# Setup order on the Vector engine: the long-tile list is built after the first batch's membership and statistics, with its sortedness flag taken from PSUM earlier and `list_step` renumbered

A Trainium2 kernel in raw Bass, reviewed for correctness before it was run.

## The reference

~~~python
import numpy as np
import jax
import jax.numpy as jnp
def _softmax(x, axis=-1):
    return jax.nn.softmax(x, axis=axis)
def _gelu(x):
    return jax.nn.gelu(x, approximate=True)
def _silu(x):
    return jax.nn.silu(x)
def _sigmoid(x):
    return jax.nn.sigmoid(x)
def _layernorm(x, axis=-1, eps=1e-05):
    m = jnp.mean(x, axis=axis, keepdims=True)
    v = jnp.var(x, axis=axis, keepdims=True)
    return (x - m) / jnp.sqrt(v + eps)
def _scatter_add(tgt, idx, src, axis=0):
    return tgt.at[idx].add(src)
def _segment_sum(src, seg, n):
    return jax.ops.segment_sum(src, seg, n)
kernel_name = 'mk_gnn_preln_d2_gnn_r32_10fe89'
def setup_inputs(seed: int=0):
    np.random.seed(seed)
    _w = jnp.asarray
    def _rec_inputs():
        import jax
        import jax.numpy as jnp
        _gk = jax.random.key(seed)
        x = -0.000202 + 1 * jax.random.normal(jax.random.fold_in(_gk, 1), (50000, 128), jnp.float32)
        src = jax.random.randint(jax.random.fold_in(_gk, 2), (50000,), 0, 50000, jnp.int32)
        dst = jax.random.randint(jax.random.fold_in(_gk, 3), (50000,), 0, 50000, jnp.int32)
        _o = jnp.argsort(dst, stable=True)
        src = src[_o]
        dst = dst[_o]
        edge_attr_64 = 0.000135552 + 1.00015 * jax.random.normal(jax.random.fold_in(_gk, 12), (50000, 64), jnp.float32)
        return (x, src, dst, edge_attr_64)
    x, src, dst, edge_attr_64 = _rec_inputs()
    def _L0_gnn_setup():
        import jax, jax.numpy as jnp
        import numpy as np
        import math
        N, D_IN, H, C = (50000, 128, 4, 32)
        E = 25000
        key = jax.random.key(seed)
        ks = jax.random.split(key, 12)
        s = 0.05
        inp = {'x': jax.random.normal(ks[0], (N, D_IN), dtype=jnp.float32), 'edge_index': jax.random.randint(ks[1], (2, E), 0, N, dtype=jnp.int32), 'Wq': jax.random.normal(ks[2], (D_IN, H * C), dtype=jnp.float32) * s, 'bq': jax.random.normal(ks[3], (H * C,), dtype=jnp.float32) * s, 'Wk': jax.random.normal(ks[4], (D_IN, H * C), dtype=jnp.float32) * s, 'bk': jax.random.normal(ks[5], (H * C,), dtype=jnp.float32) * s, 'Wv': jax.random.normal(ks[6], (D_IN, H * C), dtype=jnp.float32) * s, 'bv': jax.random.normal(ks[7], (H * C,), dtype=jnp.float32) * s, 'Wskip': jax.random.normal(ks[8], (D_IN, H * C), dtype=jnp.float32) * s, 'bskip': jax.random.normal(ks[9], (H * C,), dtype=jnp.float32) * s}
        return inp
    _L0_gnn_all = _L0_gnn_setup()
    _L0_gnn_in = {k: v for k, v in _L0_gnn_all.items() if k in ('Wq', 'bq', 'Wk', 'bk', 'Wv', 'bv', 'Wskip', 'bskip')}
    del _L0_gnn_all
    def _L1_gnn_setup():
        import jax, jax.numpy as jnp
        import numpy as np
        N_NODES = 50000
        N_EDGES = 25000
        D_FEAT = 128
        D_EDGE = 64
        EMBED = 128
        key = jax.random.key(seed)
        ks = jax.random.split(key, 6)
        node_features = jax.random.normal(ks[0], (N_NODES, D_FEAT), dtype=jnp.float32)
        senders = jax.random.randint(ks[1], (N_EDGES,), 0, N_NODES)
        receivers = jax.random.randint(ks[2], (N_EDGES,), 0, N_NODES)
        edge_features = jax.random.normal(ks[3], (N_EDGES, D_EDGE), dtype=jnp.float32)
        W_kernel = jax.random.normal(ks[4], (D_FEAT, 2 * EMBED), dtype=jnp.float32) * (2.0 / (D_FEAT + 2 * EMBED)) ** 0.5
        W_bias = jnp.zeros((2 * EMBED,), dtype=jnp.float32)
        We_kernel = jax.random.normal(ks[5], (D_EDGE, EMBED), dtype=jnp.float32) * (2.0 / (D_EDGE + EMBED)) ** 0.5
        We_bias = jnp.zeros((EMBED,), dtype=jnp.float32)
        return dict(node_features=node_features, senders=senders, receivers=receivers, edge_features=edge_features, W_kernel=W_kernel, W_bias=W_bias, We_kernel=We_kernel, We_bias=We_bias)
    _L1_gnn_all = _L1_gnn_setup()
    _L1_gnn_in = {k: v for k, v in _L1_gnn_all.items() if k in ('W_kernel', 'W_bias', 'We_kernel', 'We_bias')}
    del _L1_gnn_all
    return {'x': x, 'src': src, 'dst': dst, 'edge_attr_64': edge_attr_64, 'L0_gnn_Wq': _L0_gnn_in['Wq'], 'L0_gnn_bq': _L0_gnn_in['bq'], 'L0_gnn_Wk': _L0_gnn_in['Wk'], 'L0_gnn_bk': _L0_gnn_in['bk'], 'L0_gnn_Wv': _L0_gnn_in['Wv'], 'L0_gnn_bv': _L0_gnn_in['bv'], 'L0_gnn_Wskip': _L0_gnn_in['Wskip'], 'L0_gnn_bskip': _L0_gnn_in['bskip'], 'L1_gnn_W_kernel': _L1_gnn_in['W_kernel'], 'L1_gnn_W_bias': _L1_gnn_in['W_bias'], 'L1_gnn_We_kernel': _L1_gnn_in['We_kernel'], 'L1_gnn_We_bias': _L1_gnn_in['We_bias']}
def reference(x, src, dst, edge_attr_64, L0_gnn_Wq, L0_gnn_bq, L0_gnn_Wk, L0_gnn_bk, L0_gnn_Wv, L0_gnn_bv, L0_gnn_Wskip, L0_gnn_bskip, L1_gnn_W_kernel, L1_gnn_W_bias, L1_gnn_We_kernel, L1_gnn_We_bias):
    import jax
    import jax.numpy as jnp
    def _L0_gnn_ref(x, edge_index, Wq, bq, Wk, bk, Wv, bv, Wskip, bskip):
        import jax, jax.numpy as jnp
        import numpy as np
        import math
        N, D_IN, H, C = (50000, 128, 4, 32)
        E = 25000
        n = x.shape[0]
        q = (x @ Wq + bq).reshape(n, H, C)
        k = (x @ Wk + bk).reshape(n, H, C)
        v = (x @ Wv + bv).reshape(n, H, C)
        src, dst = (edge_index[0], edge_index[1])
        alpha = jnp.einsum('ehc,ehc->eh', q[dst], k[src]) / math.sqrt(C)
        amax = jax.ops.segment_max(alpha, dst, num_segments=n)
        ea = jnp.exp(alpha - amax[dst])
        denom = jax.ops.segment_sum(ea, dst, num_segments=n)
        alpha = ea / (denom[dst] + 1e-16)
        out = jax.ops.segment_sum(v[src] * alpha[:, :, None], dst, num_segments=n)
        out = out.reshape(n, H * C)
        out = out + (x @ Wskip + bskip)
        return out
    def _L1_gnn_ref(node_features, senders, receivers, edge_features, W_kernel, W_bias, We_kernel, We_bias):
        import jax, jax.numpy as jnp
        import numpy as np
        N_NODES = 50000
        N_EDGES = 25000
        D_FEAT = 128
        D_EDGE = 64
        EMBED = 128
        num_nodes = node_features.shape[-2]
        hW = node_features @ W_kernel + W_bias
        h_self, h = jnp.split(hW, 2, axis=-1)
        send_edges = h[senders]
        send_edges = send_edges + (edge_features @ We_kernel + We_bias)
        in_degree = jax.ops.segment_sum(jnp.ones_like(receivers), receivers, num_nodes).astype(jnp.float32)
        recv_degree = in_degree[receivers]
        send_edges = send_edges * jnp.clip(recv_degree, 1, None)[..., None]
        nodes = h_self + jax.ops.segment_sum(send_edges, receivers, num_nodes)
        return nodes
    edge_index = jnp.stack([src, dst])
    h = jnp.maximum(_layernorm(x, axis=-1), 0.0)
    x = x + _L0_gnn_ref(h, edge_index, L0_gnn_Wq, L0_gnn_bq, L0_gnn_Wk, L0_gnn_bk, L0_gnn_Wv, L0_gnn_bv, L0_gnn_Wskip, L0_gnn_bskip)
    h = jnp.maximum(_layernorm(x, axis=-1), 0.0)
    x = x + _L1_gnn_ref(h, src, dst, edge_attr_64, L1_gnn_W_kernel, L1_gnn_W_bias, L1_gnn_We_kernel, L1_gnn_We_bias)
    return x
_drawn_inputs = setup_inputs
def setup_inputs(seed=0):
    import zlib
    import numpy as np
    out = dict(_drawn_inputs(seed))
    spreads = {'L1_gnn_W_bias': (0.0, 0.1), 'L1_gnn_We_bias': (0.0, 0.1)}
    factors = {'L0_gnn_Wq': 8.0, 'L0_gnn_bq': 29.984, 'L0_gnn_Wk': 8.0, 'L0_gnn_bk': 64.0}
    for name, (base, spread) in spreads.items():
        noise = np.random.default_rng([zlib.crc32(name.encode()), seed]).standard_normal(out[name].shape)
        drawn = base * np.exp(spread * noise) if base else spread * noise
        out[name] = jnp.asarray(drawn.astype(out[name].dtype))
    for name, factor in factors.items():
        out[name] = (out[name] * factor).astype(out[name].dtype)
    return out
~~~

## The kernel before

This version passed the check below.

Parts that the change does not touch are left out, as marked.

~~~python
from contextlib import ExitStack
import numpy as np
import concourse.bass as bass
from concourse import mybir
from concourse.alu_op_type import AluOpType as ALU
F32 = mybir.dt.float32
BF16 = mybir.dt.bfloat16
I32 = mybir.dt.int32
ACT = mybir.ActivationFunctionType
AX_X = mybir.AxisListType.X
N, D, E, HEADS, DE = 50000, 128, 50000, 4, 64
CH = D // HEADS
NODES = 100
TILES = N // NODES
WIN = 128
B = 10
BATCHES = TILES // B
PAIRS = B // 2
BH = B * HEADS
FIRST = PAIRS - 1
EPS = 1e-5
BIG = 3.0e38
SCALE = 1.0 / float(np.sqrt(CH))
ROWS = 125
EROWS = E // ROWS
TG = TILES // ROWS
RSQRT_BITS = float(0x5F3759DF)
NEWTON = 3
N_IDX, N_SEG, N_STAT, N_TILE, N_MID, N_FIN = 4, 3, 4 + 3 * NEWTON, 3 * PAIRS, 4, 3 * PAIRS
N_OUT = 3 * PAIRS
def fin_count(j, n):
    return n + 1 if j == 0 else 3 + 6 * ((j - 1) // 2) + 2 * n + (j - 1) % 2 + 1
STAT_STEPS = N_STAT + 1
T_DVE = (STAT_STEPS + 8, STAT_STEPS + 6)
T_ACT = (3, 2)
T_PE = (2, 2)
C_DVE = (STAT_STEPS + 16, STAT_STEPS + 4)
C_ACT = (4, 2)
C_PE = (5, 2)
NEVER = 2.0 * TILES
class Batch:
# ... lines 42 to 53 left out
    def half(self, per, n):
        return (self.off // 2) * per + n if self.known else self.i * per + ((self.off // 2) * per + n)
def wait(eng, sem, value):
    if isinstance(value, int) and value <= 0:
        return
    eng.wait_ge(sem, value)
def pairs_ahead(k, j):
    return k.plus(j // PAIRS), j % PAIRS
def exists(k):
    return not k.known or 0 <= k.off < BATCHES
def steps(eng, body, first, last):
    inner = first + 4
    rounds = (BATCHES - 5 - inner) // 2
    for n in range(first, inner):
        body(Batch(n))
    with eng.Fori(0, rounds) as i:
        for n in (inner, inner + 1):
            body(Batch(n, i))
    for n in range(inner + 2 * rounds, last + 1):
        body(Batch(n))
def build(nc, x, edges, ea, Wq, bq, Wk, bk, Wv, bv, Ws, bs, W1, b1, We, be, out):
    x1 = nc.dram_tensor("x1_rows", (N, D), F32, kind="Internal").ap()
    starts_dram = nc.dram_tensor("window_starts", (2 * TG, ROWS), I32, kind="Internal").ap()
    with ExitStack() as ctx:
        def sb(name, shape, dt=F32):
            return ctx.enter_context(nc.sbuf_tensor("sb_" + name, shape, dt))
        def bank(name):
            return ctx.enter_context(nc.psum_tensor("ps_" + name, [128, 512], F32))
        def sem(name):
            return ctx.enter_context(nc.semaphore(name))
# ... lines 84 to 116 left out
        falls_any = sb("falls_any", [ROWS, 1])
        unsorted = sb("unsorted", [1, 3])
        tile_no = sb("tile_no", [1, TILES])
        zeros = sb("zeros", [1, TILES])
# ... lines 121 to 123 left out
        chunk_lo = sb("chunk_lo", [1, TILES])
        chunk_hi = sb("chunk_hi", [1, TILES])
        long_count_f = sb("long_count_f", [1, 1])
        long_count = sb("long_count", [1, 1], I32)
# ... lines 128 to 183 left out
        ps_hT, ps_qkv = banks[0:2], banks[2:4]
        ps_dv, ps_misc, ps_agg, ps_mT = banks[4], banks[5], banks[6], banks[7]
        ps_pair = [ps_agg, ps_mT]
        ps_t1, ps_self, ps_msg = banks[0:2], banks[2:4], [banks[4], banks[6]]
        const_load = sem("const_load")
# ... lines 189 to 199 left out
        all_edges_load = sem("all_edges_load")
        list_step = sem("list_step")
        falls_summed = sem("falls_summed")
        long_done = [sem("L0_long_done"), sem("L1_long_done")]
        class Layer:
# ... lines 205 to 215 left out
                self.cols = s("gather_cols_ready")
                self.small_turn = s("small_turn_starts")
                self.member = s("member_built")
                self.bn = s("bn_stats_done")
                self.stat = s("stat_step")
                self.seg = s("segment_step")
                self.spread = s("rows_spread")
                self.shift = s("shift_ready")
                self.relu = s("relu_done")
                self.hT = s("h_turned")
                self.hT_sb = s("h_turned_copied")
                self.mT = s("member_turned")
                self.mT_sb = s("member_turned_copied")
                self.qkv = s("qkv_ready")
                self.qkv_sb = s("qkv_copied")
                self.dv = s("skip_and_qe_ready")
                self.tile = s("tile_step")
                self.aT = s("alpha_turned")
                self.maxT = s("max_turned")
                self.mid = s("mid_step")
                self.exp = s("exp_done")
                self.agg = s("agg_ready")
                self.fin = s("fin_step")
                self.added = s("skip_added")
        class LongTiles:
            def __init__(self, n):
                def s(name):
                    return sem(f"L{n}_long_{name}")
                self.n = n
                self.rows = s("rows_loaded")
                self.edges = s("edges_loaded")
                self.feat = s("features_loaded")
                self.gathered = s("gathered")
                self.stored = s("stored")
                self.go = s("waits_over")
                self.dve_tile, self.act_tile, self.pe_tile = s("dve_tile"), s("act_tile"), s("pe_tile")
                self.dve, self.act, self.pe = s("dve_chunk"), s("act_chunk"), s("pe_chunk")
                self.first = {
                    "SP": [],
                    "Pool": [],
                    "DVE": [(self.dve_tile, T_DVE[n]), (self.dve, C_DVE[n])],
                    "Activation": [(self.act_tile, T_ACT[n]), (self.act, C_ACT[n])],
                    "PE": [(self.pe_tile, T_PE[n]), (self.pe, C_PE[n])],
                }
        L0, L1 = Layer(0), Layer(1)
        S0, S1 = LongTiles(0), LongTiles(1)
        block = ctx.enter_context(nc.Block())
        dst_rows = edges.rearrange("(r c) two -> r (c two)", c=ROWS)
        def long_tiles(eng, L, S, before, chunk, after):
            for p in range(2):
                eng.wait_ge(L.stored[p], 16 * (BATCHES // 2))
            eng.wait_ge(list_step, 12)
            count = eng.value_load(long_count[0:1, 0:1], min_val=0, max_val=TILES)
            cursor = eng.alloc_register(f"L{S.n}_cursor_{eng.engine.name}")
            chunks = eng.alloc_register(f"L{S.n}_chunks_{eng.engine.name}")
            eng.reg_mov(cursor, 0)
            eng.reg_mov(chunks, 1)
            for primed, by in S.first[eng.engine.name]:
                eng.sem_inc(primed, by)
            with eng.If(count > 0):
                with eng.Fori(1, count + 1) as i:
                    tile = eng.value_load(next_long[0:1, bass.ds(eng.snap(cursor), 1)], min_val=0, max_val=TILES - 1)
                    first = eng.value_load(first_chunk[0:1, bass.ds(tile, 1)], min_val=0, max_val=EROWS - 1)
                    end = eng.value_load(end_chunk[0:1, bass.ds(tile, 1)], min_val=1, max_val=EROWS)
                    if before:
                        before(i, tile, eng.snap(chunks))
                    with eng.Fori(first, end) as c:
                        if chunk:
                            chunk(c, tile, eng.snap(chunks))
                        eng.reg_add(chunks, chunks, 1)
                    if after:
                        after(i, tile, eng.snap(chunks))
                    eng.reg_mov(cursor, tile + 1)
        @block.sync
        def _(sp):
            for j, w in enumerate((Wq, Wk, Wv, Ws)):
                sp.dma_start(w0[:, j, :], w).then_inc(const_load, 16)
            sp.dma_start(w1[:], W1).then_inc(const_load, 16)
            sp.wait_ge(zeroed, 1)
            sp.dma_start(weaug[0:DE, 0:D], We).then_inc(const_load, 16)
            for j, b in enumerate((bq, bk, bv, bs)):
                sp.dma_start(brow[:, j, :], b.rearrange("(o n) -> o n", o=1)).then_inc(const_load, 16)
            sp.dma_start(brow[:, 4:6, :].rearrange("o j n -> o (j n)"),
                         b1.rearrange("(o n) -> o n", o=1)).then_inc(const_load, 16)
            sp.dma_start(berow[:], be.rearrange("(o n) -> o n", o=1)).then_inc(const_load, 16)
            with nc.allow_non_contiguous_dma(reason="400 words, once"):
                sp.dma_start(heads_i[:], edges.rearrange("(r c) two -> r c two", c=ROWS)[:, 0, 1:2]
                             .rearrange("r o -> o r")).then_inc(heads_load, 16)
            sp.dma_start(all_e[:], edges.rearrange("(r c) two -> r (c two)", c=EROWS)).then_inc(all_edges_load, 16)
            sp.wait_ge(list_step, 1)
            with nc.allow_non_contiguous_dma(reason="a word a partition, once"):
                sp.dma_start(next_e[0:ROWS - 1, :], edges.rearrange("(r c) two -> r c two", c=EROWS)[1:ROWS, 0, 1:2]
                             ).then_inc(all_edges_load, 16)
            sp.wait_ge(search, 9)
            sp.dma_start(starts_dram, st_i[:]).then_inc(starts_out, 16)
            sp.wait_ge(starts_out, 16)
            sp.dma_start(starts[0:1, 0:2 * TILES], starts_dram.rearrange("(o g) r -> o (g r)", o=1)
                         ).then_inc(starts_in, 16)
            sp.wait_ge(bias_step, 7)
            sp.dma_start(bsplit[0:3, :], bpart[0:1, :, :]).then_inc(bias_placed, 16)
            sp.dma_start(weaug[DE:DE + 1, :], bmsg[:]).then_inc(bias_placed, 16)
            sp.wait_ge(starts_in, 16)
            def batch_starts(k):
# ... lines 319 to 461 left out
        def _(dve):
            dve.memset(next_e[:], E).then_inc(list_step, 1)
            dve.memset(weaug[:], 0.0).then_inc(zeroed, 1)
            dve.memset(bsplit[:], 0.0).then_inc(zeroed, 1)
# ... lines 466 to 471 left out
            dve.memset(segm[:, :, 0:WIN + 1:WIN], -BIG).then_inc(zeroed, 1)
            dve.memset(eaw[:], 0.0).then_inc(zeroed, 1)
            dve.wait_ge(zeroed, 10)
            dve.memset(eaw[:, :, :, DE:DE + 1], 1.0).then_inc(zeroed, 1)
            dve.wait_ge(heads_load, 16)
            dve.tensor_copy(heads_f[:], heads_i[:]).then_inc(search, 1)
            dve.wait_ge(heads_spread, 1)
            dve.wait_ge(const_made, 10)
            for g in range(TG):
                ins = dve.tensor_scalar(cmp1[:, g, :], ps_misc[0:ROWS, 0:EROWS], thr[:, g:g + 1], None, ALU.is_lt)
            ins.then_inc(search, 1)
            dve.wait_ge(search, 2)
            dve.tensor_reduce(cnt1[:], cmp1[:], AX_X, ALU.add).then_inc(search, 1)
            dve.wait_ge(search, 3)
            dve.tensor_scalar(row_f[:], cnt1[:], -1.0, 0.0, ALU.add, ALU.max)
            dve.tensor_scalar(row_i[:], cnt1[:], -1.0, 0.0, ALU.add, ALU.max).then_inc(search, 1)
            dve.wait_ge(rows_gather, 16 * TG)
            for g in range(TG):
                ins = dve.tensor_scalar(cmp2[:, g, :], row_e[:, g, 1::2], thr[:, g:g + 1], None, ALU.is_lt)
            ins.then_inc(search, 1)
            dve.wait_ge(search, 5)
            dve.tensor_reduce(cnt2[:], cmp2[:], AX_X, ALU.add).then_inc(search, 1)
            dve.wait_ge(search, 6)
            dve.scalar_tensor_tensor(lo_f[:], row_f[:], float(ROWS), cnt2[:], ALU.mult, ALU.add).then_inc(search, 1)
            dve.wait_ge(search, 7)
            dve.tensor_scalar(st_f[:, 0:TG], lo_f[:], float(E - WIN), None, ALU.min)
            dve.tensor_copy(st_f[:, TG:2 * TG], lo_f[:]).then_inc(search, 1)
            dve.wait_ge(starts_turned, 1)
            dve.tensor_copy(st_i[:], ps_misc[0:2 * TG, 0:ROWS]).then_inc(search, 1)
            dve.wait_ge(all_edges_load, 32)
            dve.tensor_tensor(falls[:, 0:EROWS - 1], all_e[:, 3::2], all_e[:, 1:2 * EROWS - 1:2], ALU.is_lt)
            dve.tensor_tensor(falls[:, EROWS - 1:EROWS], next_e[:], all_e[:, 2 * EROWS - 1:2 * EROWS], ALU.is_lt
                              ).then_inc(list_step, 1)
            dve.wait_ge(list_step, 2)
            dve.tensor_reduce(falls_any[:], falls[:], AX_X, ALU.max).then_inc(list_step, 1)
            dve.memset(zeros[:], 0.0)
            dve.memset(starts[0:1, 2 * TILES:2 * TILES + 1], E)
            dve.wait_ge(const_load, 16 * 12)
            flat = brow[:].rearrange("o j n -> o (j n)")[:, 0:5 * D]
            dve.tensor_copy(bpart[:, 0, :], flat).then_inc(bias_step, 1)
            dve.wait_ge(bias_step, 1)
            dve.tensor_tensor(bres[:, 0, :], flat, bpart[:, 0, :], ALU.subtract).then_inc(bias_step, 1)
            dve.wait_ge(bias_step, 2)
            dve.tensor_copy(bpart[:, 1, :], bres[:, 0, :]).then_inc(bias_step, 1)
            dve.wait_ge(bias_step, 3)
            dve.tensor_tensor(bres[:, 1, :], bres[:, 0, :], bpart[:, 1, :], ALU.subtract).then_inc(bias_step, 1)
            dve.wait_ge(bias_step, 4)
            dve.tensor_copy(bpart[:, 2, :], bres[:, 1, :]).then_inc(bias_step, 1)
            dve.tensor_tensor(bmsg[:, 0:D], brow[:, 5, :], berow[:], ALU.add).then_inc(bias_step, 1)
            dve.memset(bmsg[:, D:D + 1], 1.0).then_inc(bias_step, 1)
            dve.tensor_copy(w1m[:, 0:D], w1[:, D:2 * D]).then_inc(bias_step, 1)
            def list_long_tiles():
                lo = starts[0:1, TILES:2 * TILES]
                hi = starts[0:1, TILES + 1:2 * TILES + 1]
                dve.wait_ge(starts_in, 16)
                dve.tensor_tensor(run_len, hi, starts[0:1, 0:TILES], ALU.subtract)
                dve.tensor_scalar(chunk_lo[:], lo, 1.0 / ROWS, -1.0, ALU.mult, ALU.add)
                dve.tensor_scalar(chunk_hi[:], hi, 1.0 / ROWS, 2.0, ALU.mult, ALU.add)
                dve.wait_ge(falls_summed, 1)
                dve.tensor_scalar(unsorted[:, 0:1], ps_mT[0:1, 0:1], 1.0, None, ALU.min).then_inc(list_step, 1)
                dve.wait_ge(list_step, 4)
                dve.tensor_scalar(unsorted[:, 1:2], unsorted[:, 0:1], -1.0, 1.0, ALU.mult, ALU.add)
                dve.tensor_scalar(unsorted[:, 2:3], unsorted[:, 0:1], float(EROWS), None, ALU.mult)
                dve.tensor_scalar(is_long, run_len, float(WIN), unsorted[:, 0:1], ALU.is_gt, ALU.max
                                  ).then_inc(list_step, 1)
                dve.wait_ge(list_step, 5)
                dve.tensor_scalar(first_chunk[:], chunk_lo[:], 0.0, unsorted[:, 1:2], ALU.max, ALU.mult)
                dve.tensor_scalar(end_chunk[:], chunk_hi[:], unsorted[:, 2:3], float(EROWS), ALU.max, ALU.min
                                  ).then_inc(list_step, 1)
                dve.tensor_reduce(long_count_f[:], is_long, AX_X, ALU.add).then_inc(list_step, 1)
                dve.tensor_scalar(later, is_long, -NEVER, NEVER, ALU.mult, ALU.add).then_inc(list_step, 1)
                dve.wait_ge(list_step, 8)
                dve.tensor_copy(long_count[:], long_count_f[:]).then_inc(list_step, 1)
                dve.tensor_tensor(later, later, tile_no[:], ALU.add).then_inc(list_step, 1)
                dve.wait_ge(list_step, 10)
                dve.tensor_tensor_scan(later_min[:, ::-1], zeros[:, ::-1], later[:, ::-1], 2 * NEVER,
                                       ALU.add, ALU.min).then_inc(list_step, 1)
                dve.wait_ge(list_step, 11)
                dve.tensor_scalar(next_long[:], later_min[:], float(TILES - 1), None, ALU.min).then_inc(list_step, 1)
            def idx_rows(k):
                p = k.par
                dve.wait_ge(L0.win[p], k.half(16 * B, 16 * B))
                wait(dve, L0.turned_idx, k.plus(-2).count(1, 1))
                wait(dve, L0.spread, k.plus(-2).count(1, 1))
                pairs = rows_i[:, p, :].rearrange("b (e two) -> b e two", two=2)
                dve.tensor_copy(rows_f[:, p, 0, :], pairs[:, :, 0]).then_inc(L0.idx, 1)
                dve.tensor_scalar(rows_f[:, p, 1, :], pairs[:, :, 1], n0tab[:, bass.ds(k.count(1, 0), 1)], None,
                                  ALU.subtract).then_inc(L0.idx, 1)
            def idx_cols(k):
                dve.wait_ge(L0.turned_idx, k.count(1, 1))
                cols = bass.ds(k.count(B, 0), B)
                dve.tensor_copy(src_all[:, cols], ps_misc[:, 0:B]).then_inc(L0.idx, 1)
                dve.tensor_copy(drel_all[:, cols], ps_misc[:, B:2 * B]).then_inc(L0.idx, 1)
            def gather_cols(L, k):
                dve.wait_ge(L0.idx, k.count(N_IDX, 3))
                wait(dve, L.gat[k.par], k.half(16 * B, 0))
                dve.tensor_scalar(src_idx[:, k.par, :], src_all[:, bass.ds(k.count(B, 0), B)], 0, None, ALU.add
                                  ).then_inc(L.cols, 1)
            def segment_mask(k):
                p = k.par
                dve.wait_ge(L0.spread, k.count(1, 1))
                wait(dve, L0.seg, k.plus(-1).count(N_SEG, N_SEG))
                dve.tensor_copy(drep[:], ps_misc[0:BH, 0:WIN]).then_inc(L0.seg, 1)
                dve.wait_ge(L0.seg, k.count(N_SEG, 1))
                dve.tensor_tensor(dne[:], drep[:, 1:WIN], drep[:, 0:WIN - 1], ALU.not_equal).then_inc(L0.seg, 1)
                dve.wait_ge(L0.seg, k.count(N_SEG, 2))
                dve.tensor_scalar(segm[:, p, 1:WIN], dne[:], -BIG, None, ALU.mult).then_inc(L0.seg, 1)
            def members(L, k, first, last, used):
                p, tiles = k.par, last - first
                dve.wait_ge(L0.idx, k.count(N_IDX, 4))
                wait(dve, L.agg, used)
                dve.tensor_tensor(member[:, p, first:last, :],
                                  drel_all[:, bass.ds(k.count(B, first), tiles)].unsqueeze(2)
                                  .to_broadcast([128, tiles, NODES]),
                                  iota[:].unsqueeze(1).to_broadcast([128, tiles, NODES]), ALU.is_equal
                                  ).then_inc(L.member, 1)
            def source_stats(L, k, first=0, last=B):
                p = k.par
                if first == 0:
                    dve.wait_ge(L.gat[p], k.half(16 * B, 16 * B))
                    wait(dve, L.stat, k.plus(-2).count(N_STAT, 1))
                for t in range(first, last):
                    ins = dve.bn_stats(st[:, p, B + t, :], xs[:, p, t, :])
                if last == B:
                    ins.then_inc(L.bn, 1)
            def node_stats(L, k, part):
                p = k.par
                first, last = ((0, 2 * FIRST), (2 * FIRST, B))[part]
                dve.wait_ge(L.xn[part][p], k.half(16, 16))
# ... lines 601 to 606 left out
            def stat_math(n, p, c):
# ... lines 608 to 611 left out
                if n == 1:
                    dve.scalar_tensor_tensor(sd2[:, c], sdif[:, c], 0.25, sdif[:, c], ALU.mult, ALU.mult)
                    return dve.tensor_scalar(sv2[:, c], svar[:, c], 1.0 / D, EPS, ALU.mult, ALU.add)
                if n == 2:
                    return dve.tensor_tensor(var[:, c], sd2[:, c], sv2[:, c], ALU.add)
                if n == 3:
                    return dve.tensor_scalar(guess[:, 0, c], var[:, c].bitcast(I32), -0.5, RSQRT_BITS,
                                             ALU.mult, ALU.add)
                if n == N_STAT:
                    return dve.scalar_tensor_tensor(shift[:, p, c], ssum[:, c], -0.5, rstd[:, p, c],
                                                    ALU.mult, ALU.mult)
                m = (n - 4) // 3
                y = guess[:, m % 2, c].bitcast(F32)
                if (n - 4) % 3 == 0:
                    return dve.tensor_tensor(nwt[:, 0, c], y, y, ALU.mult)
                if (n - 4) % 3 == 1:
                    return dve.scalar_tensor_tensor(nwt[:, 1, c], nwt[:, 0, c], -0.5, var[:, c], ALU.mult, ALU.mult)
                better = guess[:, (m + 1) % 2, c].bitcast(F32) if m < NEWTON - 1 else rstd[:, p, c]
                return dve.scalar_tensor_tensor(better, nwt[:, 1, c], 1.5, y, ALU.add, ALU.mult)
            def stat_step(L, k, n):
                if n == 0:
# ... lines 633 to 659 left out
            def weigh(k):
# ... lines 661 to 664 left out
                dve.tensor_tensor(vw[:, p, :, 0:D].rearrange("e t (h c) -> e t h c", **split),
                                  qkv[:, p, :, 2 * D:3 * D].rearrange("e t (h c) -> e t h c", **split),
                                  vw[:, p, :, D:D + HEADS].unsqueeze(3).to_broadcast([128, B, HEADS, CH]),
                                  ALU.mult).then_inc(L0.mid, 1)
            def pair_scores(k, j):
                p = k.par
# ... lines 671 to 674 left out
                dve.tensor_tensor(prod[:], ps_dv[:, 2 * D:4 * D].rearrange("e (t c) -> e t c", t=2),
                                  qkv[:, p, t2, D:2 * D], ALU.mult).then_inc(L0.tile, 1)
                if j == 0:
                    wait(dve, L0.added, k.plus(-2).count(1, 1))
# ... lines 679 to 687 left out
            def out_step(k, j, n):
# ... lines 689 to 700 left out
                else:
                    if j == 0:
                        wait(dve, L0.stored[p], k.half(16, 0))
                    ins = dve.tensor_tensor(xo[:, p, t2, :].rearrange("n t (h c) -> n t h c", h=HEADS),
                                            a[:, :, 0:D].rearrange("n t (h c) -> n t h c", h=HEADS),
                                            rden[:, j % 2].unsqueeze(3).to_broadcast([NODES, 2, HEADS, CH]), ALU.mult)
                ins.then_inc(L0.fin, 1)
            def step0(k):
# ... lines 709 to 717 left out
                            stat_step(L0, k.plus(1), n)
                if prev:
                    pair_scores(k.plus(-1), PAIRS - 1)
                if nxt:
                    source_stats(L0, k.plus(1), 5, B)
                    node_stats(L0, k.plus(1), 0)
                if prev:
                    segment_max(k.plus(-1))
                if nxt:
                    node_stats(L0, k.plus(1), 1)
                stats(0)
                if prev:
                    below_max(k.plus(-1))
                stats(1)
                if this:
                    pair_scores(k, 0)
                stats(2, 3, 4, 5)
                if prev:
                    weigh(k.plus(-1))
                stats(6, 7, 8, 9)
                if this:
                    pair_scores(k, 1)
                stats(10, 11)
                outs(0)
                stats(12, 13)
                if nxt:
                    segment_mask(k.plus(1))
                if nxt3:
                    idx_rows(k.plus(3))
                outs(1, 2)
                if this:
                    pair_scores(k, 2)
                if nxt:
                    members(L0, k.plus(1), 0, 6, k.plus(-1).count(PAIRS, 3))
                if nxt3:
                    idx_cols(k.plus(3))
                    gather_cols(L0, k.plus(3))
                outs(3, 4)
                if this:
                    pair_scores(k, 3)
                if nxt:
                    members(L0, k.plus(1), 6, B, k.plus(-1).count(PAIRS, PAIRS))
                if nxt2:
                    source_stats(L0, k.plus(2), 0, 5)
            for n in range(2):
                idx_rows(Batch(n))
                idx_cols(Batch(n))
                gather_cols(L0, Batch(n))
            segment_mask(Batch(0))
            idx_rows(Batch(2))
            idx_cols(Batch(2))
            list_long_tiles()
            members(L0, Batch(0), 0, 6, 0)
            members(L0, Batch(0), 6, B, 0)
            all_stats(L0, Batch(0))
            gather_cols(L0, Batch(2))
            source_stats(L0, Batch(1), 0, 5)
            steps(dve, step0, 0, BATCHES)
            def sum_step(k, j, n):
                p, q = k.par, (k.par * PAIRS + j) % 2
                t2 = slice(2 * j, 2 * j + 2)
                a = ps_self[q][0:NODES, 0:2 * D].rearrange("n (t c) -> n t c", t=2)
                m = ps_msg[q][0:NODES, 0:2 * (D + 4)].rearrange("n (t c) -> n t c", t=2)
                if n == 0:
                    dve.wait_ge(L1.qkv, k.count(B, 2 * j + 2))
                    wait(dve, L1.tile, k.count(N_OUT, 3 * j))
                    dve.tensor_tensor(yself[:], xn[:, p, t2, :], a, ALU.add).then_inc(L1.tile, 1)
                elif n == 1:
                    dve.tensor_scalar(deg[:], m[:, :, D:D + 1], 1.0, None, ALU.max).then_inc(L1.tile, 1)
                else:
                    dve.wait_ge(L1.tile, k.count(N_OUT, 3 * j + 2))
                    if j == 0:
                        wait(dve, L1.stored[p], k.half(16, 0))
                    for t in range(2):
                        ins = dve.scalar_tensor_tensor(xo[:, p, 2 * j + t, :], m[:, t, 0:D], deg[:, t, :],
                                                       yself[:, t, :], ALU.mult, ALU.add)
                    ins.then_inc(L1.tile, 1)
            def step1(k):
                nxt, nxt2, nxt3 = (exists(k.plus(n)) for n in (1, 2, 3))
                def sums(j, first):
                    for n in range(3):
                        sum_step(k, j, n)
                        if nxt and first is not None:
                            stat_step(L1, k.plus(1), first + n)
                if nxt:
                    node_stats(L1, k.plus(1), 0)
                sums(0, None)
                if nxt:
                    node_stats(L1, k.plus(1), 1)
                    stat_step(L1, k.plus(1), 0)
                sums(1, 1)
                if nxt:
                    for n in range(4, 9):
                        stat_step(L1, k.plus(1), n)
                    for n in range(9, STAT_STEPS):
                        stat_step(L1, k.plus(1), n)
                if nxt3:
                    gather_cols(L1, k.plus(3))
                sums(2, None)
                if nxt:
                    members(L1, k.plus(1), 0, B, k.plus(-1).count(B, B))
                sums(3, None)
                if nxt2:
                    source_stats(L1, k.plus(2), 0, 5)
                sums(4, None)
                if nxt2:
                    source_stats(L1, k.plus(2), 5, B)
            def long_node_stats(S):
                def before(i, tile, n):
# ... lines 827 to 856 left out
            def long_chunk0(c, tile, n):
                S, base = S0, n * C_DVE[0] + (STAT_STEPS + 4)
                long_members(S, tile, n)
                dve.wait_ge(S.dve, n * C_DVE[0] + 2)
                dve.tensor_scalar(outside[:], member[0:ROWS, 0, 0, :], -1.0, BIG, ALU.add, ALU.mult).then_inc(S.dve, 1)
                long_source_stats(S, n, 3)
                dve.wait_ge(S.act, n * C_ACT[0] + 3)
                dve.tensor_tensor(prod[0:ROWS, 0, :], ps_dv[0:ROWS, 0:D], qkv[0:ROWS, 0, 0, D:2 * D], ALU.mult
                                  ).then_inc(S.dve, 1)
                dve.wait_ge(S.dve, base + 1)
# ... lines 867 to 869 left out
                for h in range(HEADS):
                    ins = dve.scalar_tensor_tensor(masked[:, h, :], member[0:ROWS, 0, 0, :], alpha[0:ROWS, 0, h:h + 1],
                                                   outside[:], ALU.mult, ALU.add)
                ins.then_inc(S.dve, 1)
                dve.wait_ge(S.pe, n * C_PE[0] + 3)
# ... lines 875 to 885 left out
                dve.wait_ge(S.dve, base + 8)
                dve.tensor_scalar(dl[0:ROWS, 0:HEADS], dl[0:ROWS, 0:HEADS], 0.0, None, ALU.min).then_inc(S.dve, 1)
                dve.wait_ge(S.act, n * C_ACT[0] + 4)
                dve.tensor_tensor(vw[0:ROWS, 0, 0, 0:D].rearrange("e (h c) -> e h c", h=HEADS),
                                  qkv[0:ROWS, 0, 0, 2 * D:3 * D].rearrange("e (h c) -> e h c", h=HEADS),
                                  vw[0:ROWS, 0, 0, D:D + HEADS].unsqueeze(2).to_broadcast([ROWS, HEADS, CH]),
                                  ALU.mult).then_inc(S.dve, 1)
                dve.tensor_tensor(acc[:, 0:D].rearrange("n (h c) -> n h c", h=HEADS),
                                  acc[:, 0:D].rearrange("n (h c) -> n h c", h=HEADS),
                                  rescale[:].unsqueeze(2).to_broadcast([NODES, HEADS, CH]), ALU.mult)
                dve.tensor_tensor(acc[:, D:D + HEADS], acc[:, D:D + HEADS], rescale[:], ALU.mult).then_inc(S.dve, 1)
                dve.wait_ge(S.dve, base + 11)
                dve.wait_ge(S.pe, n * C_PE[0] + 5)
                dve.tensor_tensor(acc[:], acc[:], ps_agg[0:NODES, 0:D + HEADS], ALU.add).then_inc(S.dve, 1)
            def long_finish0(i, tile, n):
# ... lines 901 to 906 left out
                dve.tensor_tensor(xo[:, 0, 0, :].rearrange("n (h c) -> n h c", h=HEADS),
                                  acc[:, 0:D].rearrange("n (h c) -> n h c", h=HEADS),
                                  rden[:, 0, 0, :].unsqueeze(2).to_broadcast([NODES, HEADS, CH]), ALU.mult
                                  ).then_inc(S.dve_tile, 1)
                dve.wait_ge(S.dve_tile, base + 3)
# ... lines 912 to 917 left out
            def long_finish1(i, tile, n):
# ... lines 919 to 921 left out
                dve.scalar_tensor_tensor(xo[:, 0, 0, :], acc[:, 0:D], deg[:, 0, :], yself[:, 0, :],
                                         ALU.mult, ALU.add).then_inc(S1.dve_tile, 1)
            long_tiles(dve, L0, S0, long_node_stats(S0), long_chunk0, long_finish0)
            dve.wait_ge(long_done[0], 1)
# ... lines 926 to 934 left out
        def _(act):
# ... lines 936 to 963 left out
            def copy_memberT(k, g):
                t, n = 4 * g, min(4, B - 4 * g)
                act.wait_ge(L0.mT, k.count(3, g + 1))
                if g == 0:
                    wait(act, L0.dv, k.plus(-2).count(PAIRS, PAIRS))
                nc.scalar.copy(memberT[:, k.par, t:t + n, :],
                               ps_mT[0:NODES, 0:n * WIN].rearrange("n (t e) -> n t e", e=WIN)).then_inc(L0.mT_sb, 1)
            def exps(k):
                p = k.par
# ... lines 973 to 1030 left out
            def long_chunk0(c, tile, n):
                long_relu(S0, n)
                act.wait_ge(S0.pe, n * C_PE[0] + 1)
                nc.scalar.copy(hT[:, 0, 0, 1, 0:ROWS], ps_hT[0][:, 0:ROWS])
                nc.scalar.copy(memberT[:, 0, 0, 0:ROWS], ps_mT[0:NODES, 0:ROWS]).then_inc(S0.act, 1)
                act.wait_ge(S0.pe, n * C_PE[0] + 2)
                nc.scalar.copy(qkv[0:ROWS, 0, 0, D:3 * D], ps_qkv[1][0:ROWS, 0:2 * D]).then_inc(S0.act, 1)
# ... lines 1038 to 1055 left out
        def _(pe):
# ... lines 1057 to 1061 left out
            nc.tensor.transpose(ps_misc[0:2 * TG, 0:ROWS], st_f[:], ident[0:ROWS, 0:ROWS]).then_inc(starts_turned, 1)
            pe.wait_ge(list_step, 3)
            nc.tensor.matmul(ps_mT[0:1, 0:1], falls_any[:], ones[0:ROWS, 0:1], start=True, stop=True
                             ).then_inc(falls_summed, 1)
            pe.wait_ge(bias_placed, 32)
            pe.wait_ge(bias_step, 8)
# ... lines 1068 to 1086 left out
            def turn_members(k, g):
# ... lines 1088 to 1091 left out
                if g == 0:
                    wait(pe, L0.fin, k.plus(-2).count(N_FIN, fin_count(3, 2)))
                for n in range(min(4, B - t)):
                    last = nc.tensor.transpose(ps_mT[0:NODES, n * WIN:(n + 1) * WIN], member[:, p, t + n, :], ident[:])
                last.then_inc(L0.mT, 1)
            def turn_h(k, j):
# ... lines 1098 to 1241 left out
            def long_chunk0(c, tile, n):
                S, dve_base = S0, n * C_DVE[0] + (STAT_STEPS + 4)
                pe.wait_ge(S.act, n * C_ACT[0] + 1)
                nc.tensor.transpose(ps_hT[0][:, 0:ROWS], hs[0:ROWS, 0, 0, :], ident[0:ROWS, 0:ROWS])
                nc.tensor.transpose(ps_mT[0:NODES, 0:ROWS], member[0:ROWS, 0, 0, :], ident[0:ROWS, 0:ROWS]
                                    ).then_inc(S.pe, 1)
                pe.wait_ge(S.act, n * C_ACT[0] + 2)
# ... lines 1249 to 1282 left out
_ORDER = ["x", "edges", "edge_attr_64", "L0_gnn_Wq", "L0_gnn_bq", "L0_gnn_Wk", "L0_gnn_bk", "L0_gnn_Wv", "L0_gnn_bv",
          "L0_gnn_Wskip", "L0_gnn_bskip", "L1_gnn_W_kernel", "L1_gnn_W_bias", "L1_gnn_We_kernel", "L1_gnn_We_bias"]
def kernel(**inputs):
# ... lines 1286 to 1291 left out
    args = [nc.dram_tensor(n, a.shape, mybir.dt.from_np(a.dtype), kind="ExternalInput").ap() for n, a in ins.items()]
    out = nc.dram_tensor("out_rows", (N, D), F32, kind="ExternalOutput").ap()
# ... lines 1294 to 1297 left out
~~~

## The change

The list of long tiles is only needed by the fallback loops after each layer's main pipeline, so building it should not delay batch 0. The change moves `list_long_tiles()` behind the first `members`, `all_stats`, `gather_cols` and `source_stats`, letting the other engines start sooner. The one value the list takes from PSUM, the sum of falls in `ps_mT`, is copied to `unsorted[:, 0:1]` during setup, before the pipeline uses that bank. `chunk_hi` gains its own `list_step` increment, and later waits move up by one.

~~~diff
--- before.py
+++ after.py
@@ -263,9 +263,9 @@
         dst_rows = edges.rearrange("(r c) two -> r (c two)", c=ROWS)
         def long_tiles(eng, L, S, before, chunk, after):
             for p in range(2):
                 eng.wait_ge(L.stored[p], 16 * (BATCHES // 2))
-            eng.wait_ge(list_step, 12)
+            eng.wait_ge(list_step, 13)
             count = eng.value_load(long_count[0:1, 0:1], min_val=0, max_val=TILES)
             cursor = eng.alloc_register(f"L{S.n}_cursor_{eng.engine.name}")
             chunks = eng.alloc_register(f"L{S.n}_chunks_{eng.engine.name}")
             eng.reg_mov(cursor, 0)
@@ -519,35 +519,35 @@
             dve.tensor_copy(bpart[:, 2, :], bres[:, 1, :]).then_inc(bias_step, 1)
             dve.tensor_tensor(bmsg[:, 0:D], brow[:, 5, :], berow[:], ALU.add).then_inc(bias_step, 1)
             dve.memset(bmsg[:, D:D + 1], 1.0).then_inc(bias_step, 1)
             dve.tensor_copy(w1m[:, 0:D], w1[:, D:2 * D]).then_inc(bias_step, 1)
+            dve.wait_ge(falls_summed, 1)
+            dve.tensor_scalar(unsorted[:, 0:1], ps_mT[0:1, 0:1], 1.0, None, ALU.min).then_inc(list_step, 1)
             def list_long_tiles():
                 lo = starts[0:1, TILES:2 * TILES]
                 hi = starts[0:1, TILES + 1:2 * TILES + 1]
                 dve.wait_ge(starts_in, 16)
                 dve.tensor_tensor(run_len, hi, starts[0:1, 0:TILES], ALU.subtract)
                 dve.tensor_scalar(chunk_lo[:], lo, 1.0 / ROWS, -1.0, ALU.mult, ALU.add)
-                dve.tensor_scalar(chunk_hi[:], hi, 1.0 / ROWS, 2.0, ALU.mult, ALU.add)
-                dve.wait_ge(falls_summed, 1)
-                dve.tensor_scalar(unsorted[:, 0:1], ps_mT[0:1, 0:1], 1.0, None, ALU.min).then_inc(list_step, 1)
-                dve.wait_ge(list_step, 4)
+                dve.tensor_scalar(chunk_hi[:], hi, 1.0 / ROWS, 2.0, ALU.mult, ALU.add).then_inc(list_step, 1)
+                dve.wait_ge(list_step, 5)
                 dve.tensor_scalar(unsorted[:, 1:2], unsorted[:, 0:1], -1.0, 1.0, ALU.mult, ALU.add)
                 dve.tensor_scalar(unsorted[:, 2:3], unsorted[:, 0:1], float(EROWS), None, ALU.mult)
                 dve.tensor_scalar(is_long, run_len, float(WIN), unsorted[:, 0:1], ALU.is_gt, ALU.max
                                   ).then_inc(list_step, 1)
-                dve.wait_ge(list_step, 5)
+                dve.wait_ge(list_step, 6)
                 dve.tensor_scalar(first_chunk[:], chunk_lo[:], 0.0, unsorted[:, 1:2], ALU.max, ALU.mult)
                 dve.tensor_scalar(end_chunk[:], chunk_hi[:], unsorted[:, 2:3], float(EROWS), ALU.max, ALU.min
                                   ).then_inc(list_step, 1)
                 dve.tensor_reduce(long_count_f[:], is_long, AX_X, ALU.add).then_inc(list_step, 1)
                 dve.tensor_scalar(later, is_long, -NEVER, NEVER, ALU.mult, ALU.add).then_inc(list_step, 1)
-                dve.wait_ge(list_step, 8)
+                dve.wait_ge(list_step, 9)
                 dve.tensor_copy(long_count[:], long_count_f[:]).then_inc(list_step, 1)
                 dve.tensor_tensor(later, later, tile_no[:], ALU.add).then_inc(list_step, 1)
-                dve.wait_ge(list_step, 10)
+                dve.wait_ge(list_step, 11)
                 dve.tensor_tensor_scan(later_min[:, ::-1], zeros[:, ::-1], later[:, ::-1], 2 * NEVER,
                                        ALU.add, ALU.min).then_inc(list_step, 1)
-                dve.wait_ge(list_step, 11)
+                dve.wait_ge(list_step, 12)
                 dve.tensor_scalar(next_long[:], later_min[:], float(TILES - 1), None, ALU.min).then_inc(list_step, 1)
             def idx_rows(k):
                 p = k.par
                 dve.wait_ge(L0.win[p], k.half(16 * B, 16 * B))
@@ -765,14 +765,14 @@
                 gather_cols(L0, Batch(n))
             segment_mask(Batch(0))
             idx_rows(Batch(2))
             idx_cols(Batch(2))
-            list_long_tiles()
             members(L0, Batch(0), 0, 6, 0)
             members(L0, Batch(0), 6, B, 0)
             all_stats(L0, Batch(0))
             gather_cols(L0, Batch(2))
             source_stats(L0, Batch(1), 0, 5)
+            list_long_tiles()
             steps(dve, step0, 0, BATCHES)
             def sum_step(k, j, n):
                 p, q = k.par, (k.par * PAIRS + j) % 2
                 t2 = slice(2 * j, 2 * j + 2)
~~~

## The check

The check is the build for the chip, then a run in the instruction-level simulator with its race detector on. The run must end, and the outputs must be finite and agree with the reference within bounds. The ways it can end:

A. it passes
B. a data race: two accesses to the same memory (SBUF, PSUM or DRAM) that nothing orders, a PSUM bank conflict among them
C. a semaphore race: a wait that different increments can meet, or an increment or clear that is not ordered with a wait and can change what the wait sees
D. deadlock or hang: instructions wait on each other for ever, whether the build finds the cycle, the simulator stops, or the run times out
E. NaN or inf turns up in an output or on the way
F. wrong values: finite, but they differ from the reference by more than the check allows
G. a read of memory that was never written or still holds another tile's data, or an access out of bounds
H. the build refuses the kernel: no space, an operand or instruction that the hardware rules do not allow, or a check of the builder such as low-precision accumulation
I. the chip stops the program with an error

## The review, before the run

**PSUM bank `ps_mT`, the first risk of moving the call.** PE writes `ps_mT[0:1, 0:1]` with the `falls_any` matmul. Later `turn_members` overwrites the same bank once `members` has run. If the read had stayed inside `list_long_tiles()`, it would now come after `members(L0, Batch(0), ...)` and race with those transposes.

The read is hoisted instead. `dve.wait_ge(falls_summed, 1)` and the `unsorted[:, 0:1]` copy now precede `idx_rows(Batch(0))`. The read is thus earlier in the Vector queue than any `L.member` increment.

No wait on `list_step` 4 stands between the read and `members`. However, the kernel already relies on a later increment covering earlier work of the same engine. `row_f` has no increment and is covered by `row_i`. `run_len` and `chunk_lo` have none and are covered by the next one. `gather_cols` also waits on `L0.idx`, which the Vector engine raises after the read.

**Deadlock from the earlier `falls_summed` wait.** After `starts_turned`, PE waits only for `list_step >= 3` before the matmul. Vector gives that third increment with `falls_any`, well before its new wait. PE's `bias_placed` and `bias_step` waits come after the matmul. SP needs `bias_step` 7, and all eight bias increments precede the new wait. No cycle found.

**`list_step` counted out.**
- `next_e` memset gives 1, `falls` 2, `falls_any` 3.
- Hoisted `unsorted` gives 4, `chunk_hi` 5, `is_long` 6.
- `end_chunk` gives 7, `long_count_f` 8, first `later` 9.
- `long_count` gives 10, second `later` 11, `later_min` 12, `next_long` 13.

The waits match:
- 5 stands before reading `run_len` and `unsorted[:, 0:1]`.
- 6 stands before `first_chunk` and `end_chunk`, which read `chunk_lo`, `chunk_hi` and `unsorted[:, 1:3]`.
- 9 stands before `long_count` and the second `later`.
- 11 stands before the scan, and 12 before `next_long`.
- 13 stands in `long_tiles` on every engine.

SP's wait for 1 and PE's wait for 3 are unchanged. Every increment comes from the one Vector queue, so no wait can be met by a different set of increments.

**Inputs at the later position.** `starts` is filled by the `starts_in` DMA and by the memset of its last word; the function still waits on `starts_in`, and only reads follow. `zeros` and `tile_no` are ready long before. `next_long`, `first_chunk`, `end_chunk` and `long_count` are read by `value_load` only after `list_step` 13.

**Pipeline order.** None of the moved-ahead calls uses a list result. `gather_cols(L0, Batch(2))` waits for `L0.gat[0]` at 160, which is batch 0's gather. `source_stats(L0, Batch(1), 0, 5)` raises nothing; its `L.bn` increment still comes from the second half in `step0`. Per-batch semaphore counts do not change.

**Least trusted: what `run_len`, `is_long` and `later` are.** They are used without `[:]`, so they are views, and their definitions are not shown. `all_stats` now releases ACT's normalisation, PE's turns and ACT's copies into `hT` and `qkv` while the list is being built. If a view lay in `hs`, `hT`, `memberT` or `qkv`, this would be a race that the old order prevented.

Sizes close part of this. Each view needs 500 fp32 words on partition 0. The statistics scratch is far smaller, and `prod` holds 256 words.

The names sit naturally beside `zeros` and `chunk_lo`, among setup buffers. A dedicated tensor, or dead setup scratch such as `cmp1` (4 × 400 words) or `bres`, would be safe. A view in `xo` would be safe too, because its first write follows the list's wait for 12, which covers every access to the three views. No shown line settles the matter.

**Numerics, shapes and bounds.** Arithmetic, operands and dtypes are the same as in the passing version. The hoisted copy reads one PSUM operand into SBUF, as before. Nothing new is allocated.

Chances: A 83%, B 10%, C 1%, D 2%, E 0.5%, F 2%, G 0.5%, H 0.5%, I 0.5%.

Forecast: A

## The result

The version passed the check.

## An earlier try

An earlier version of this change failed with a data race:

~~~text
RaceCondition: Single-core race (core 0)
READ(sb_cmp1) without proper synchronization with prior op WRITE(sb_cmp1) which is DVE instruction #106, but this READ is only synchronized with DVE instructions through #98.
Prior Instruction I-3821 : DVE TensorTensor wait:S[starts_in]>=16 out=[dt.float32@sb_cmp1_set:[[1600, 1], [1, 500]]] in=[dt.int32@sb_starts_set+501:[[1001, 1], [1, 500]], dt.int32@sb_starts_set:[[1001, 1], [1, 500]]] op=AluOpType.subtract 
Current Instruction I-3827 : DVE TensorScalarPtr out=[dt.float32@sb_cmp1_set+500:[[1600, 1], [1, 500]]] in=[dt.float32@sb_cmp1_set:[[1600, 1], [1, 500]], 128, dt.float32@sb_unsorted_set:[[3, 1], [1, 1]]] op0=AluOpType.is_gt reverse0=False op1=AluOpType.max reverse1=False apply_transpose=False is_tensor_scalar_addr=False is_scalar_tensor_tensor=False is_tensor_tensor_scan=False negate_second_output=False  update:S[list_step]++1
~~~

From that version to this one:

~~~diff
--- before.py
+++ after.py
@@ -258,19 +258,19 @@
                     "PE": [(self.pe_tile, T_PE[n]), (self.pe, C_PE[n])],
                 }
         L0, L1 = Layer(0), Layer(1)
         S0, S1 = LongTiles(0), LongTiles(1)
         block = ctx.enter_context(nc.Block())
         dst_rows = edges.rearrange("(r c) two -> r (c two)", c=ROWS)
         def long_tiles(eng, L, S, before, chunk, after):
             for p in range(2):
                 eng.wait_ge(L.stored[p], 16 * (BATCHES // 2))
-            eng.wait_ge(list_step, 12)
+            eng.wait_ge(list_step, 13)
             count = eng.value_load(long_count[0:1, 0:1], min_val=0, max_val=TILES)
             cursor = eng.alloc_register(f"L{S.n}_cursor_{eng.engine.name}")
             chunks = eng.alloc_register(f"L{S.n}_chunks_{eng.engine.name}")
             eng.reg_mov(cursor, 0)
             eng.reg_mov(chunks, 1)
             for primed, by in S.first[eng.engine.name]:
                 eng.sem_inc(primed, by)
             with eng.If(count > 0):
                 with eng.Fori(1, count + 1) as i:
@@ -522,37 +522,37 @@
             dve.tensor_copy(w1m[:, 0:D], w1[:, D:2 * D]).then_inc(bias_step, 1)
             dve.wait_ge(falls_summed, 1)
             dve.tensor_scalar(unsorted[:, 0:1], ps_mT[0:1, 0:1], 1.0, None, ALU.min).then_inc(list_step, 1)
             def list_long_tiles():
                 lo = starts[0:1, TILES:2 * TILES]
                 hi = starts[0:1, TILES + 1:2 * TILES + 1]
                 dve.wait_ge(starts_in, 16)
                 dve.tensor_tensor(run_len, hi, starts[0:1, 0:TILES], ALU.subtract)
                 dve.tensor_scalar(chunk_lo[:], lo, 1.0 / ROWS, -1.0, ALU.mult, ALU.add)
-                dve.tensor_scalar(chunk_hi[:], hi, 1.0 / ROWS, 2.0, ALU.mult, ALU.add)
-                dve.wait_ge(list_step, 4)
+                dve.tensor_scalar(chunk_hi[:], hi, 1.0 / ROWS, 2.0, ALU.mult, ALU.add).then_inc(list_step, 1)
+                dve.wait_ge(list_step, 5)
                 dve.tensor_scalar(unsorted[:, 1:2], unsorted[:, 0:1], -1.0, 1.0, ALU.mult, ALU.add)
                 dve.tensor_scalar(unsorted[:, 2:3], unsorted[:, 0:1], float(EROWS), None, ALU.mult)
                 dve.tensor_scalar(is_long, run_len, float(WIN), unsorted[:, 0:1], ALU.is_gt, ALU.max
                                   ).then_inc(list_step, 1)
-                dve.wait_ge(list_step, 5)
+                dve.wait_ge(list_step, 6)
                 dve.tensor_scalar(first_chunk[:], chunk_lo[:], 0.0, unsorted[:, 1:2], ALU.max, ALU.mult)
                 dve.tensor_scalar(end_chunk[:], chunk_hi[:], unsorted[:, 2:3], float(EROWS), ALU.max, ALU.min
                                   ).then_inc(list_step, 1)
                 dve.tensor_reduce(long_count_f[:], is_long, AX_X, ALU.add).then_inc(list_step, 1)
                 dve.tensor_scalar(later, is_long, -NEVER, NEVER, ALU.mult, ALU.add).then_inc(list_step, 1)
-                dve.wait_ge(list_step, 8)
+                dve.wait_ge(list_step, 9)
                 dve.tensor_copy(long_count[:], long_count_f[:]).then_inc(list_step, 1)
                 dve.tensor_tensor(later, later, tile_no[:], ALU.add).then_inc(list_step, 1)
-                dve.wait_ge(list_step, 10)
+                dve.wait_ge(list_step, 11)
                 dve.tensor_tensor_scan(later_min[:, ::-1], zeros[:, ::-1], later[:, ::-1], 2 * NEVER,
                                        ALU.add, ALU.min).then_inc(list_step, 1)
-                dve.wait_ge(list_step, 11)
+                dve.wait_ge(list_step, 12)
                 dve.tensor_scalar(next_long[:], later_min[:], float(TILES - 1), None, ALU.min).then_inc(list_step, 1)
             def idx_rows(k):
                 p = k.par
                 dve.wait_ge(L0.win[p], k.half(16 * B, 16 * B))
                 wait(dve, L0.turned_idx, k.plus(-2).count(1, 1))
                 wait(dve, L0.spread, k.plus(-2).count(1, 1))
                 pairs = rows_i[:, p, :].rearrange("b (e two) -> b e two", two=2)
                 dve.tensor_copy(rows_f[:, p, 0, :], pairs[:, :, 0]).then_inc(L0.idx, 1)
                 dve.tensor_scalar(rows_f[:, p, 1, :], pairs[:, :, 1], n0tab[:, bass.ds(k.count(1, 0), 1)], None,
~~~

## Which parts matter

Each of these was run through the same check:

- the change without its part at lines 267 to 267 (from `eng.wait_ge(list_step, 12)`) of the kernel before: passed the check
- the change without its part at lines 529 to 532 (from `dve.tensor_scalar(chunk_hi[:], hi, 1.0 / ROWS, 2.0, ALU.mult, ALU.add)`) of the kernel before: failed with a data race ("RaceCondition: Single-core race (core 0) / READ(sb_unsorted) without proper synchronization with prior op WRITE(sb_unsorted) which is DVE instruction #109, but this READ is only synchronized with DVE instructions through #98. / Prior Instruction I-3825 : DVE TensorScalarPtr wait:S[falls_summed]>=1 out=[dt.float32@sb_unsorted_set:[[3, 1], [1, 1]]] in=[dt.float32@ps_b7_set:[[512, 1], [1, 1]], 1] op0=AluOpType.min reverse0=False op1=AluOpType.bypass reverse1=False apply_transpose=False is_tensor_scalar_addr=False is_scalar_tensor_tensor=False is_tensor_tens")
- the change without its part at lines 543 to 549 (from `dve.wait_ge(list_step, 8)`) of the kernel before: failed with a data race ("RaceCondition: Single-core race (core 0) / READ(sb_cmp1) without proper synchronization with prior op WRITE(sb_cmp1) which is DVE instruction #115, but this READ is only synchronized with DVE instructions through #114. / Prior Instruction I-3832 : DVE TensorScalarPtr out=[dt.float32@sb_cmp1_set+1000:[[1600, 1], [1, 500]]] in=[dt.float32@sb_cmp1_set+500:[[1600, 1], [1, 500]], -1000, 1000] op0=AluOpType.mult reverse0=False op1=AluOpType.add reverse1=False apply_transpose=False is_tensor_scalar_addr=False is_scalar_tensor_tensor=False is_tensor_tensor_scan=")

## Why

**The flag read from `ps_mT`.** In setup PE writes the sum of falls to `ps_mT[0:1, 0:1]`, and the pipeline later fills that bank with `turn_members`. The Vector engine now takes the value behind `dve.wait_ge(falls_summed, 1)`, ahead of the first `idx_rows` and both `members` calls. Any `L0.member` increment therefore comes after the read in the Vector queue. PE's wait at the head of `turn_members` is left out, so that last link rests on the pass itself.

**The wait before `is_long`.** This is the place the runs decide. Hoisting the copy moves its `list_step` increment, the fourth, ahead of `run_len`, `chunk_lo` and `chunk_hi`. A wait for 4 inside `list_long_tiles()` is then already met and covers none of them.

The earlier try kept `dve.wait_ge(list_step, 4)` there and failed. `is_long` read `run_len`, DVE instruction #106, while synchronized only through #98.

The shown code fits #98. `source_stats(L0, Batch(1), 0, 5)` is five `bn_stats`, and the `gather_cols` before it is one instruction. Counting back from #106, these are #101 to #105 and #100. So #99 is the last instruction of `all_stats` and #98 the one before it, after the hoisted copy, and the wait for 4 added nothing. This assumes that every Vector instruction is numbered once.

In this version `chunk_hi` carries `.then_inc(list_step, 1)` and the wait is for 5. One queue gives the increments, so 5 covers `run_len`, `chunk_lo`, `chunk_hi` and the earlier `unsorted[:, 0:1]`.

**The run without lines 529 to 532.** It restored the inner copy and the wait for 4. The hoisted copy had already met that wait, so the read of `unsorted` was not ordered behind its second write, #109. The count of increments was right again, since the second copy gives one more, and the version still failed. What matters is which instruction gives the number. That variant also read `ps_mT` late, in #109 itself; the printed report is about `unsorted` and the run stopped there, so it does not settle what the late read does.

**The waits after it.** The increments are:
- 6 `is_long`, 7 `end_chunk`, 8 `long_count_f`, 9 the first `later`;
- 10 `long_count`, 11 the second `later`, 12 `later_min`, 13 `next_long`.

The waits for 6, 9, 11 and 12 each name the last write that the readers up to the next wait need. With 8, 10 and 11 left in place, the second `later` read the first one's output, #115, while synchronized only through #114, which is `long_count_f`. One unit short was a race here.

**The wait for 13 in `long_tiles`.** The version with 12 there passed, so this part is not needed for the check. Each engine first waits for `L.stored[p]` to reach 16 × 25 on both parities. Stores of layer results should follow `fin` or `tile` increments that the Vector engine gives after `next_long`. That would order the read, but the store's own waits are left out. Also, `next_long` is read only under `eng.If(count > 0)`, and whether any tile was long in the run is not shown. The runs do not separate the two reasons.

**The views.** The reports place `run_len`, `is_long` and `later` in `sb_cmp1` at offsets 0, 500 and 1000, in a row of 1600 words. In the shown code `cmp1` serves only the search, whose `tensor_reduce` into `cnt1` is over by then.

**Not run:** the hoist without the moved call, and the moved call without the hoist. No timing is shown.

## On a chip

The Trainium skill's VectorE page reports that, with no semaphore between them, a Vector instruction can read the previous one's result stale, a `[P,1]` scalar operand in particular; the waits for 5, 6, 9, 11 and 12 supply that order. Its PSUM page says two engines in one bank and quadrant at once raise an error on the chip; that the hoisted read of `ps_mT` stays clear of PE's transposes rests on the race detector's pass and on a PE wait that is left out. No run on a chip and no time is shown.

## The review in hindsight

The forecast was right, and the `list_step` table decided it: "Hoisted `unsorted` gives 4, `chunk_hi` 5, `is_long` 6", set against "5 stands before reading `run_len` and `unsorted[:, 0:1]`". It set each wait beside the reads behind it, which is the point where the earlier try and two of the cut-down versions failed.

The place it trusted least, the storage behind `run_len`, `is_long` and `later`, is settled by the race reports: `sb_cmp1`, one of the candidates it called safe.

It listed the wait for 13 among those that match without asking whether `L.stored` already orders it; the run with 12 passed. That does not touch the forecast. Its statement that a read left inside `list_long_tiles()` would race with the transposes was not shown: the version with that read stopped on `unsorted`, and the printed report says nothing of a conflict in the bank.

## What to carry to other kernels

When an instruction that carries an increment is moved ahead of others, list again which writes each wait value now covers. A number that once stood for several earlier writes may be reached before any of them. A correct total is not enough: check that the increment which reaches each value comes after the last write its reader needs, on the same engine too. Where an increment moves ahead of a group it used to cover, check that another increment follows the last write of that group and that the wait is for the number which that increment gives.
